# Attention phases rescheduled onto one global step clock, with the key/query preparation and the output normalisation split into stages of their own

A Trainium2 kernel in raw Bass, reviewed for correctness before it was run.

## The reference

~~~python
import numpy as np
import jax
import jax.numpy as jnp
def _softmax(x, axis=-1):
    return jax.nn.softmax(x, axis=axis)
def _gelu(x):
    return jax.nn.gelu(x, approximate=True)
def _silu(x):
    return jax.nn.silu(x)
def _sigmoid(x):
    return jax.nn.sigmoid(x)
def _layernorm(x, axis=-1, eps=1e-05):
    m = jnp.mean(x, axis=axis, keepdims=True)
    v = jnp.var(x, axis=axis, keepdims=True)
    return (x - m) / jnp.sqrt(v + eps)
def _scatter_add(tgt, idx, src, axis=0):
    return tgt.at[idx].add(src)
def _segment_sum(src, seg, n):
    return jax.ops.segment_sum(src, seg, n)
kernel_name = 'mk_adaln_d2_jaxref_r8_0a9a56'
def setup_inputs(seed: int=0):
    np.random.seed(seed)
    _w = jnp.asarray
    def _L0_attn_setup():
        import jax, jax.numpy as jnp
        import numpy as np
        B, T, D, H = (2, 256, 128, 16)
        key = jax.random.key(seed)
        k0, k1, k2, k3 = jax.random.split(key, 4)
        s = 0.02
        return {'x': jax.random.normal(k0, (B, T, D), dtype=jnp.float32), 'Wqkv': jax.random.normal(k1, (3 * D, D), dtype=jnp.float32) * s, 'Wout': jax.random.normal(k2, (D, D), dtype=jnp.float32) * s, 'bout': jax.random.normal(k3, (D,), dtype=jnp.float32) * s}
    _L0_attn_in = _L0_attn_setup()
    def _L0_ffn_setup():
        import jax, jax.numpy as jnp
        import numpy as np
        B, T, D, F, E = (2, 128, 128, 512, 8)
        EPS = 1e-06
        key = jax.random.key(seed)
        k = jax.random.split(key, 5)
        scale = 0.02
        return {'x': jax.random.normal(k[0], (B, T, D), dtype=jnp.float32), 'rms_w': jnp.ones((D,), dtype=jnp.float32), 'gate_w': jax.random.normal(k[1], (E, D), dtype=jnp.float32) * scale, 'W1': jax.random.normal(k[2], (E, D, F), dtype=jnp.float32) * scale, 'b1': jnp.zeros((E, F), dtype=jnp.float32), 'W2': jax.random.normal(k[3], (E, F, D), dtype=jnp.float32) * scale, 'b2': jnp.zeros((E, D), dtype=jnp.float32)}
    _L0_ffn_in = _L0_ffn_setup()
    _L0_c = _w((lambda *s: np.random.randn(*s).astype(np.float32) * 0.05)(4, 128))
    _L0_wmod = _w((lambda *s: np.random.randn(*s).astype(np.float32) * 0.05)(128, 6 * 128) * 128 ** (-0.5))
    def _L1_attn_setup():
        import jax, jax.numpy as jnp
        import numpy as np
        B, S, H, NH, P = (1, 256, 128, 16, 2)
        D = H // NH
        SCALE = 1.0 / np.sqrt(D).astype(np.float32)
        def _lin(x, W, b):
            return x @ W + b
        def _split_heads(x):
            return x.reshape(*x.shape[:-2], x.shape[-2], NH, D).swapaxes(-3, -2)
        def _merge_heads(x):
            return x.swapaxes(-3, -2).reshape(*x.shape[:-3], x.shape[-2], H)
        key = jax.random.key(seed)
        ks = jax.random.split(key, 20)
        w = lambda k, i, o: jax.random.normal(k, (i, o), jnp.float32) * 0.02
        inp = {'hidden_states': jax.random.normal(ks[0], (B, S, H), jnp.float32), 'past_states': jax.random.normal(ks[1], (P, B, S, H), jnp.float32), 'Wq': w(ks[2], H, H), 'bq': jnp.zeros((H,), jnp.float32), 'Wk': w(ks[3], H, H), 'bk': jnp.zeros((H,), jnp.float32), 'Wv': w(ks[4], H, H), 'bv': jnp.zeros((H,), jnp.float32), 'Wo': w(ks[5], H, H), 'bo': jnp.zeros((H,), jnp.float32), 'Wrq': w(ks[6], H, H), 'brq': jnp.zeros((H,), jnp.float32), 'Wrk': w(ks[7], H, H), 'brk': jnp.zeros((H,), jnp.float32), 'Wrv': w(ks[8], H, H), 'brv': jnp.zeros((H,), jnp.float32), 'Wg': w(ks[9], 2 * H, H), 'bg': jnp.zeros((H,), jnp.float32)}
        return inp
    _L1_attn_in = _L1_attn_setup()
    def _L1_ffn_setup():
        import jax, jax.numpy as jnp
        import numpy as np
        B, T, D, F, E, TOP_K = (2, 256, 128, 512, 8, 2)
        INIT = 0.02
        key = jax.random.key(seed)
        k0, k1, k2, k3, k4 = jax.random.split(key, 5)
        x = jax.random.normal(k0, (B, T, D), dtype=jnp.float32)
        Wg = jax.random.normal(k1, (D, E), dtype=jnp.float32) * INIT
        W1 = jax.random.normal(k2, (E, D, F), dtype=jnp.float32) * INIT
        W3 = jax.random.normal(k3, (E, D, F), dtype=jnp.float32) * INIT
        W2 = jax.random.normal(k4, (E, F, D), dtype=jnp.float32) * INIT
        return {'x': x, 'Wg': Wg, 'W1': W1, 'W3': W3, 'W2': W2}
    _L1_ffn_in = _L1_ffn_setup()
    _L1_c = _w((lambda *s: np.random.randn(*s).astype(np.float32) * 0.05)(4, 128))
    _L1_wmod = _w((lambda *s: np.random.randn(*s).astype(np.float32) * 0.05)(128, 6 * 128) * 128 ** (-0.5))
    _d = {'L0_attn_x': _L0_attn_in['x'], 'L0_attn_Wqkv': _L0_attn_in['Wqkv'], 'L0_attn_Wout': _L0_attn_in['Wout'], 'L0_attn_bout': _L0_attn_in['bout'], 'L0_ffn_rms_w': _L0_ffn_in['rms_w'], 'L0_ffn_gate_w': _L0_ffn_in['gate_w'], 'L0_ffn_W1': _L0_ffn_in['W1'], 'L0_ffn_b1': _L0_ffn_in['b1'], 'L0_ffn_W2': _L0_ffn_in['W2'], 'L0_ffn_b2': _L0_ffn_in['b2'], 'L0_c': _L0_c, 'L0_wmod': _L0_wmod, 'L1_attn_past_states': _L1_attn_in['past_states'], 'L1_attn_Wq': _L1_attn_in['Wq'], 'L1_attn_bq': _L1_attn_in['bq'], 'L1_attn_Wk': _L1_attn_in['Wk'], 'L1_attn_bk': _L1_attn_in['bk'], 'L1_attn_Wv': _L1_attn_in['Wv'], 'L1_attn_bv': _L1_attn_in['bv'], 'L1_attn_Wo': _L1_attn_in['Wo'], 'L1_attn_bo': _L1_attn_in['bo'], 'L1_attn_Wrq': _L1_attn_in['Wrq'], 'L1_attn_brq': _L1_attn_in['brq'], 'L1_attn_Wrk': _L1_attn_in['Wrk'], 'L1_attn_brk': _L1_attn_in['brk'], 'L1_attn_Wrv': _L1_attn_in['Wrv'], 'L1_attn_brv': _L1_attn_in['brv'], 'L1_attn_Wg': _L1_attn_in['Wg'], 'L1_attn_bg': _L1_attn_in['bg'], 'L1_ffn_Wg': _L1_ffn_in['Wg'], 'L1_ffn_W1': _L1_ffn_in['W1'], 'L1_ffn_W3': _L1_ffn_in['W3'], 'L1_ffn_W2': _L1_ffn_in['W2'], 'L1_c': _L1_c, 'L1_wmod': _L1_wmod}
    _x0 = _d['L0_attn_x']
    _d['L0_attn_x'] = jax.random.normal(jax.random.fold_in(jax.random.key(seed), 1), (4, 512, 128), dtype=_x0.dtype)
    del _x0
    return _d
def reference(L0_attn_x, L0_attn_Wqkv, L0_attn_Wout, L0_attn_bout, L0_ffn_rms_w, L0_ffn_gate_w, L0_ffn_W1, L0_ffn_b1, L0_ffn_W2, L0_ffn_b2, L0_c, L0_wmod, L1_attn_past_states, L1_attn_Wq, L1_attn_bq, L1_attn_Wk, L1_attn_bk, L1_attn_Wv, L1_attn_bv, L1_attn_Wo, L1_attn_bo, L1_attn_Wrq, L1_attn_brq, L1_attn_Wrk, L1_attn_brk, L1_attn_Wrv, L1_attn_brv, L1_attn_Wg, L1_attn_bg, L1_ffn_Wg, L1_ffn_W1, L1_ffn_W3, L1_ffn_W2, L1_c, L1_wmod):
    def _L0_attn_ref(x, Wqkv, Wout, bout):
        import jax, jax.numpy as jnp
        import numpy as np
        B, T, D, H = (2, 256, 128, 16)
        b, t, d = x.shape
        h = H
        dh = d // h
        qkv = x @ Wqkv.T
        q, k, v = jnp.split(qkv, 3, axis=-1)
        def merge_heads(z):
            return z.reshape(b, t, h, dh).transpose(0, 2, 1, 3)
        q, k, v = map(merge_heads, (q, k, v))
        scale = dh ** (-0.5)
        dots = jnp.einsum('bhid,bhjd->bhij', q, k) * scale
        causal_mask = jnp.triu(jnp.ones((t, t), dtype=bool), 1)
        dots = jnp.where(causal_mask, -jnp.inf, dots)
        attn = jax.nn.softmax(dots, axis=-1)
        out = jnp.einsum('bhij,bhjd->bhid', attn, v)
        out = out.transpose(0, 2, 1, 3).reshape(b, t, d)
        return out @ Wout.T + bout
    def _L0_ffn_ref(x, rms_w, gate_w, W1, b1, W2, b2):
        import jax, jax.numpy as jnp
        import numpy as np
        B, T, D, F, E = (2, 128, 128, 512, 8)
        EPS = 1e-06
        ms = jnp.mean(x * x, axis=-1, keepdims=True)
        xn = x * jax.lax.rsqrt(ms + EPS) * rms_w
        logits = jnp.einsum('btd,ed->bte', xn, gate_w)
        scores = jax.nn.softmax(logits, axis=-1)
        top1_idx = jnp.argmax(scores, axis=-1)
        top1_score = jnp.max(scores, axis=-1)
        out = jnp.zeros_like(xn)
        for e in range(E):
            h = jax.nn.silu(jnp.einsum('btd,df->btf', xn, W1[e]) + b1[e])
            ye = jnp.einsum('btf,fd->btd', h, W2[e]) + b2[e]
            out = jnp.where((top1_idx == e)[..., None], ye, out)
        return out * top1_score[..., None]
    def _L1_attn_ref(hidden_states, past_states, Wq, bq, Wk, bk, Wv, bv, Wo, bo, Wrq, brq, Wrk, brk, Wrv, brv, Wg, bg):
        import jax, jax.numpy as jnp
        import numpy as np
        B, S, H, NH, P = (1, 256, 128, 16, 2)
        D = H // NH
        SCALE = 1.0 / np.sqrt(D).astype(np.float32)
        def _lin(x, W, b):
            return x @ W + b
        def _split_heads(x):
            return x.reshape(*x.shape[:-2], x.shape[-2], NH, D).swapaxes(-3, -2)
        def _merge_heads(x):
            return x.swapaxes(-3, -2).reshape(*x.shape[:-3], x.shape[-2], H)
        q = _split_heads(_lin(hidden_states, Wq, bq))
        k = _split_heads(_lin(hidden_states, Wk, bk))
        v = _split_heads(_lin(hidden_states, Wv, bv))
        scores = jnp.einsum('bhsd,bhtd->bhst', q, k) * SCALE
        attn = jax.nn.softmax(scores, axis=-1)
        ctx = jnp.einsum('bhst,bhtd->bhsd', attn, v)
        output = _lin(_merge_heads(ctx), Wo, bo)
        rq = _split_heads(_lin(output, Wrq, brq))
        rk = _split_heads(_lin(past_states, Wrk, brk))
        rv = _split_heads(_lin(past_states, Wrv, brv))
        rscores = jnp.einsum('bhsd,pbhtd->pbhst', rq, rk) * SCALE
        rattn = jax.nn.softmax(rscores, axis=-1)
        rctx = jnp.einsum('pbhst,pbhtd->pbhsd', rattn, rv)
        recursive_output = _merge_heads(rctx).mean(axis=0)
        gate = jax.nn.sigmoid(_lin(jnp.concatenate([output, recursive_output], axis=-1), Wg, bg))
        output = output * (1.0 - gate) + recursive_output * gate
        return output
    def _L1_ffn_ref(x, Wg, W1, W3, W2):
        import jax, jax.numpy as jnp
        import numpy as np
        B, T, D, F, E, TOP_K = (2, 256, 128, 512, 8, 2)
        INIT = 0.02
        Bb, Tt, Dd = x.shape
        xf = x.reshape(-1, Dd)
        logits = xf @ Wg
        top_v, top_i = jax.lax.top_k(logits, TOP_K)
        top_w = jax.nn.softmax(top_v, axis=-1)
        h1 = jnp.einsum('nd,edf->enf', xf, W1)
        h3 = jnp.einsum('nd,edf->enf', xf, W3)
        y = jnp.einsum('enf,efd->end', jax.nn.silu(h1) * h3, W2)
        y = jnp.transpose(y, (1, 0, 2))
        sel = jnp.take_along_axis(y, top_i[:, :, None], axis=1)
        out = jnp.sum(sel * top_w[:, :, None], axis=1)
        return out.reshape(Bb, Tt, Dd)
    x = L0_attn_x
    mod = (_silu(L0_c) @ L0_wmod).reshape(L0_c.shape[0], 6, 1, -1)
    sa, ca, ga, sb, cb, gb = (mod[:, 0], mod[:, 1], mod[:, 2], mod[:, 3], mod[:, 4], mod[:, 5])
    ga = (2 * (ga >= 0) - 1) * jnp.maximum(jnp.abs(ga), 0.25)
    gb = (2 * (gb >= 0) - 1) * jnp.maximum(jnp.abs(gb), 0.25)
    h = _layernorm(x, axis=-1) * (1 + ca) + sa
    x = x + ga * _L0_attn_ref(h, L0_attn_Wqkv, L0_attn_Wout, L0_attn_bout)
    h = _layernorm(x, axis=-1) * (1 + cb) + sb
    x = x + gb * _L0_ffn_ref(h, L0_ffn_rms_w, L0_ffn_gate_w, L0_ffn_W1, L0_ffn_b1, L0_ffn_W2, L0_ffn_b2)
    mod = (_silu(L1_c) @ L1_wmod).reshape(L1_c.shape[0], 6, 1, -1)
    sa, ca, ga, sb, cb, gb = (mod[:, 0], mod[:, 1], mod[:, 2], mod[:, 3], mod[:, 4], mod[:, 5])
    ga = (2 * (ga >= 0) - 1) * jnp.maximum(jnp.abs(ga), 0.25)
    gb = (2 * (gb >= 0) - 1) * jnp.maximum(jnp.abs(gb), 0.25)
    h = _layernorm(x, axis=-1) * (1 + ca) + sa
    x = x + ga * _L1_attn_ref(h, L1_attn_past_states, L1_attn_Wq, L1_attn_bq, L1_attn_Wk, L1_attn_bk, L1_attn_Wv, L1_attn_bv, L1_attn_Wo, L1_attn_bo, L1_attn_Wrq, L1_attn_brq, L1_attn_Wrk, L1_attn_brk, L1_attn_Wrv, L1_attn_brv, L1_attn_Wg, L1_attn_bg)
    h = _layernorm(x, axis=-1) * (1 + cb) + sb
    x = x + gb * _L1_ffn_ref(h, L1_ffn_Wg, L1_ffn_W1, L1_ffn_W3, L1_ffn_W2)
    return x
_drawn_inputs = setup_inputs
def setup_inputs(seed=0):
    import zlib
    import numpy as np
    out = dict(_drawn_inputs(seed))
    spreads = {'L0_ffn_rms_w': (1.0, 0.6),
     'L0_ffn_b1': (0.0, 0.8),
     'L0_ffn_b2': (0.0, 0.8),
     'L1_attn_bq': (0.0, 0.8),
     'L1_attn_bk': (0.0, 0.8),
     'L1_attn_bv': (0.0, 0.8),
     'L1_attn_bo': (0.0, 0.678),
     'L1_attn_brq': (0.0, 0.8),
     'L1_attn_brk': (0.0, 0.8),
     'L1_attn_brv': (0.0, 0.616),
     'L1_attn_bg': (0.0, 0.8)}
    factors = {'L0_attn_Wqkv': 8.0,
     'L0_attn_Wout': 8.0,
     'L0_attn_bout': 8.0,
     'L0_ffn_gate_w': 8.0,
     'L0_ffn_W1': 8.0,
     'L0_ffn_W2': 8.0,
     'L0_c': 7.614,
     'L0_wmod': 8.0,
     'L1_attn_past_states': 8.0,
     'L1_attn_Wq': 8.0,
     'L1_attn_Wk': 8.0,
     'L1_attn_Wv': 8.0,
     'L1_attn_Wo': 8.0,
     'L1_attn_Wrq': 8.0,
     'L1_attn_Wrk': 8.0,
     'L1_attn_Wrv': 8.0,
     'L1_attn_Wg': 8.0,
     'L1_ffn_Wg': 8.0,
     'L1_ffn_W1': 8.0,
     'L1_ffn_W3': 8.0,
     'L1_ffn_W2': 8.0,
     'L1_c': 2.999,
     'L1_wmod': 3.061}
    for name, (base, spread) in spreads.items():
        noise = np.random.default_rng([zlib.crc32(name.encode()), seed]).standard_normal(out[name].shape)
        drawn = base * np.exp(spread * noise) if base else spread * noise
        out[name] = jnp.asarray(drawn.astype(out[name].dtype))
    for name, factor in factors.items():
        out[name] = (out[name] * factor).astype(out[name].dtype)
    return out
~~~

## The kernel before

This version passed the check below.

Parts that the change does not touch are left out, as marked.

~~~python
from contextlib import ExitStack
import concourse.bass as bass
from concourse import mybir
F32 = mybir.dt.float32
F32R = mybir.dt.float32r
BF16 = mybir.dt.bfloat16
I32 = mybir.dt.int32
U32 = mybir.dt.uint32
ALU = mybir.AluOpType
ACT = mybir.ActivationFunctionType
AX = mybir.AxisListType
NB, NT, D, H, DH = 4, 16, 128, 16, 8
F, E = 512, 8
SCALE = DH ** -0.5
HI = -4096
QKW = 1040
def call(method, *args, **kw):
    return method, args, kw
class Queues:
    ENGINES = ("pe", "dve", "act", "pool", "sp")
    def __init__(self, nc, ctx):
        self.nc, self.ctx = nc, ctx
        self.items = {e: [] for e in self.ENGINES}
        self.sems = {e: ctx.enter_context(nc.semaphore("s_" + e)) for e in self.ENGINES}
        self.count = {}
    def put(self, eng, fn, *waits, sig=True):
        if sig:
            self.count[eng] = self.count.get(eng, 0) + 1
        self.items[eng].append((flat(waits), fn, eng if sig else None, 1))
        return (eng, self.count.get(eng, 0))
    def dma(self, eng, sem, fn, *waits):
        if sem not in self.sems:
            self.sems[sem] = self.ctx.enter_context(self.nc.semaphore("d_" + sem))
        self.count[sem] = self.count.get(sem, 0) + 16
        self.items[eng].append((flat(waits), fn, sem, 16))
        return (sem, self.count[sem])
    def now(self, *engs):
        return [(e, self.count[e]) for e in engs if self.count.get(e)]
    def emit(self, name, eng):
        seen = {}
        for waits, fn, sem, k in self.items[name]:
            need = {}
            for s, v in waits:
                need[s] = max(need.get(s, 0), v)
            for s, v in need.items():
                if seen.get(s, 0) < v:
                    eng.wait_ge(self.sems[s], v)
                    seen[s] = v
            if fn is None:
                continue
            method, args, kw = fn
            ins = method(*args, **kw)
            if sem is not None:
                ins.then_inc(self.sems[sem], k)
def flat(waits):
    out = []
    for w in waits:
        if isinstance(w, list):
            out += flat(w)
        elif w is not None:
            out.append(w)
    return out
def drive(*gens):
    gens = [g for g in gens if g is not None]
    while gens:
        for g in list(gens):
            try:
                next(g)
            except StopIteration:
                gens.remove(g)
def program(nc, d):
    with ExitStack() as ctx:
        Q = Queues(nc, ctx)
        base = (nc.sbuf_base + 63) // 64 * 64
        top = [base]
        def at(name, shape, dt, off):
            return nc.alloc_sbuf_tensor_at(name, shape, dt, offset=off)
        def sb(name, shape, dt=F32):
            n = 4 if dt != BF16 else 2
            for s in shape[1:]:
                n *= s
            off = top[0]
            top[0] = (off + n + 63) // 64 * 64
            return at(name, shape, dt, off)
        def ps(name, n):
            return ctx.enter_context(nc.psum_tensor(name, [128, n], F32))
        misc = ps("misc", 512)
        pv = ps("pv", 512)
# ... lines 89 to 99 left out
        modT = [sb(f"modT{l}", [128, 6, 4]) for l in range(2)]
        modB = [[sb(f"modB{l}{b}", [128, 512 - 256 * l]) for b in range(NB)] for l in range(2)]
        sgn = sb("sgn", [128, 256])
        wqkv = [sb(f"wqkv{l}", [128, 384]) for l in range(2)]
# ... lines 104 to 126 left out
        QK = [sb(f"QK{i}", [128, 4, QKW]) for i in range(2)]
        Va = [sb(f"Va{i}", [128, 4, H, 32]) for i in range(2)]
        Kbd = [sb(f"Kbd{i}", [128, 4, 512], F32R) for i in range(3)]
        Ksb = [sb(f"Ksb{i}", [128, 512], F32R) for i in range(2)]
        Qa = [sb(f"Qa{i}", [128, 512], F32R) for i in range(2)]
        Qb = [sb(f"Qb{i}", [128, 512], F32R) for i in range(2)]
        Et = [sb(f"Et{i}", [128, 2, 512]) for i in range(4)]
        PVs = [sb(f"PVs{i}", [128, 512]) for i in range(2)]
        M = [sb(f"M{i}", [128, 4, 4, 2]) for i in range(2)]
        R = sb("R", [128, 4, 4])
# ... lines 137 to 143 left out
        RV = sb("RV", [128, 4, H, 32])
# ... lines 145 to 197 left out
        S = {"misc": [], "pv": [], "mx": [[], []], "st": [[], []], "E": [[] for _ in range(4)],
# ... lines 199 to 204 left out
        def dve(fn, *w):
            return Q.put("dve", fn, *w)
        def act(fn, *w):
            return Q.put("act", fn, *w)
        def pool(fn, *w):
# ... lines 210 to 221 left out
        def modulation(l):
# ... lines 223 to 231 left out
            for b in range(NB):
# ... lines 233 to 244 left out
                if l == 0:
                    t_modB[l][b] = dve(call(nc.vector.tensor_scalar, m[:, 384:512], m[:, 384:512], 1.0, None,
                                                                      ALU.add), s)
                yield
        drive(modulation(0))
        drive(modulation(1))
        done = Q.now("pe")
        load("w1", W1[:, :, :], d["L0W1"].rearrange("e p f -> p e f"), done)
        load("w2", W2[:, :, :, :].rearrange("p e c n -> p (e c) n"),
             d["L0W2"].rearrange("e (c p) n -> p (e c) n", p=128), done)
        def ln_stats(waits, eps):
            tok = []
            for t in range(NT):
                tok.append(dve(call(nc.vector.bn_stats, stats[:, t, :], x[:, t, :]), waits(t)))
            for t in range(NT):
                a = dve(call(nc.vector.bn_aggr, mv[:, t, :], stats[:, t, :]), tok[t], S.get("mv"))
            a = dve(call(nc.vector.tensor_scalar, rstd[:, :, :], mv[:, :, 1:2], eps, None, ALU.add), a)
            a = act(call(nc.scalar.activation, rstd[:, :, :], rstd[:, :, :], ACT.Sqrt), a)
            return dve(call(nc.vector.reciprocal, rstd[:, :, :], rstd[:, :, :]), a)
        def split_q(buf, src, n, waits):
            q = QK[buf]
            def v(o):
                return q[:, 0:n, 0:512].rearrange("p t (h r) -> p t h r", r=32)[:, :, :, o:o + 8]
            s = src.rearrange("p (t h r) -> p t h r", t=n, r=8)
            a = []
            for t in range(n):
                h = dve(call(nc.vector.tensor_scalar, v(0)[:, t].bitcast(I32), s[:, t].bitcast(I32), HI, None,
                                                       ALU.bitwise_and), waits)
                a.append(dve(call(nc.vector.tensor_tensor, v(8)[:, t], s[:, t], v(0)[:, t], ALU.subtract), h))
            c = pool(call(nc.gpsimd.tensor_copy, v(16), v(0)), h, waits)
            z = pool(call(nc.gpsimd.memset, v(24)[:, :, :, 0:4], 0.0), waits)
            return a[-1], [a[-1], c, z]
        def prep_qkv(l, b, k, lnt):
            buf = k % 2
            a = None
            for t in range(4):
                n = 4 * b + t
                a = dve(call(nc.vector.tensor_scalar, xh[:, t * 128:(t + 1) * 128], x[:, n, :], mv[:, n, 0:1],
                                                            rstd[:, n, :], ALU.subtract, ALU.mult), lnt, S["xh"])
            yield
            tok = transposes(lambda t: xh[:, t * 128:(t + 1) * 128], 4, a)
            S["xh"] = [tok]
            a = dve(call(nc.vector.tensor_scalar, hT[:, :], misc[:, :], modT[l][:, 1, b:b + 1], modT[l][:, 0, b:b + 1],
                                              ALU.mult, ALU.add), tok, t_modT[l], S["hT"])
            S["misc"] = [a]
            yield
            q, v = QK[buf], Va[buf]
            for t in range(4):
                w = S["misc"]
# ... lines 294 to 298 left out
                def qk(o, t=t):
                    return q[:, t, :].rearrange("p (two n) -> p two n", two=2)[:, :, 0:512] \
                        .rearrange("p two (h r) -> p two h r", r=32)[:, :, :, o:o + 8]
                s = misc[:, 0:256].rearrange("p (two h r) -> p two h r", two=2, r=8)
                h = dve(call(nc.vector.tensor_scalar, qk(0).bitcast(I32), s.bitcast(I32), HI, None,
                                                              ALU.bitwise_and), tok, S["QK"][buf])
                lo = dve(call(nc.vector.tensor_tensor, qk(8), s, qk(0), ALU.subtract), h)
                vv = dve(call(nc.vector.tensor_copy,
                    v[:, t, :, 0:8], misc[:, 256:384].rearrange("p (h r) -> p h r", r=8)), tok, S["V"][buf])
                S["misc"] = [lo, vv]
                yield
            S["hT"] = [tok]
            q4 = q[:, :, 0:512].rearrange("p t (h r) -> p t h r", r=32)
            k4 = q[:, :, 512:1024].rearrange("p t (h r) -> p t h r", r=32)
            c = pool(call(nc.gpsimd.tensor_copy, q4[:, :, :, 16:24], q4[:, :, :, 0:8]), h, S["QK"][buf])
            c = pool(call(nc.gpsimd.tensor_copy, k4[:, :, :, 0:8], k4[:, :, :, 8:16]), h, S["QK"][buf])
            c = pool(call(nc.gpsimd.memset, q4[:, :, :, 24:28], 0.0), S["QK"][buf])
            S["QK"][buf] = [lo, c]
            S["V"][buf] = [vv]
            S["rdy", k] = [lo, c, vv]
        units = []
        def kprep(u):
            kind, k, b, g = units[u]
            if kind == "rec":
                return None
            q, i, i3 = QK[k % 2], u % 2, u % 3
            tok = transposes(lambda t: q[:, t, 512 + g * 128:512 + (g + 1) * 128], 4, S["rdy", k])
            S["QK"][k % 2].append(tok)
            a = act(call(nc.scalar.activation, Ksb[i][:, :], misc[:, :], ACT.Copy), tok, S["Ksb"][i])
            S["misc"] = [a]
            for j in range(4):
                r = slice(32 * j, 32 * j + 32)
                t = Q.dma("sp", f"kbd{i3}", call(nc.sync.dma_start, Kbd[i3][r, j, :].bitcast(F32), Ksb[i][r, :].bitcast(F32)),
                          a, S["Kbd"][i3])
            S["Ksb"][i] = [t]
            S["kbd", u] = t
        def front(u):
            kind, k, b, g = units[u]
            i = u % 2
            rec, causal = kind == "rec", kind == "L0"
            q = QK[k % 2]
            qt = [q[:, t, g * 128:(g + 1) * 128] for t in range(4)]
            tok = transposes(lambda t: qt[t], 4, S["rdy", k])
            a = act(call(nc.scalar.activation, Qa[i][:, :], misc[:, :], ACT.Copy), tok, S["Qa"][i])
            S["misc"] = [a]
            yield
            kb = RKbd[:, g] if rec else Kbd[u % 3]
            kt = S["rkbd"] if rec else S["kbd", u]
            red = None
            for t in range(4):
                n = 128 * (t + 1) if causal else 512
                for j in range(4):
                    m = mx[S["mi"] % 2]
                    free = S["mx"][S["mi"] % 2]
                    tok = pe(call(nc.tensor.matmul,
                        m[:, 0:n], Qa[i][:, t * 128:(t + 1) * 128], kb[:, j, 0:n], start=True, stop=True),
                        free, a, kt, sig=not causal)
                    if causal:
                        tok = pe(call(nc.tensor.matmul, m[:, n - 128:n], identb[:, :], maskb[:, :],
                                                              start=False, stop=True, skip_group_check=True),
                                 t_idb, t_mkb, sig=True)
                    if rec:
                        red = dve(call(nc.vector.tensor_reduce,
                            M[i][:, t, j, :], m[:, :].rearrange("p (two n) -> p two n", two=2), AX.X, ALU.max),
                            tok, S["M"][i])
                    else:
                        red = dve(call(nc.vector.tensor_reduce,
                            M[i][:, t, j, 0:1], m[:, 0:n], AX.X, ALU.max), tok, S["M"][i])
                    S["mx"][S["mi"] % 2] = [red]
                    S["mi"] += 1
                    if j % 2:
                        yield
                if t == 1 and u + 1 < len(units) and S.get(("rdy", units[u + 1][1])) is not None:
                    kprep(u + 1)
            S["Qa"][i] = [tok]
            npp = 2 if rec else 1
            for p in range(npp):
                mc = q[:, :, g * 128:(g + 1) * 128].rearrange("p t (j r) -> p t j r", r=32)
                def col(c, mc=mc, p=p):
                    return mc[:, :, :, 24 + 2 * p + c]
                mp = M[i][:, :, :, p]
                h = dve(call(nc.vector.tensor_scalar, col(0).bitcast(I32), mp.bitcast(I32), HI, None,
                                                                  ALU.bitwise_and), red, S["rdy", k])
                lo = dve(call(nc.vector.tensor_tensor, col(1), mp, col(0), ALU.subtract), h)
            S["M"][i] = [lo]
            yield
            tok = transposes(lambda t: qt[t], 4, lo)
            S["QK"][k % 2].append(tok)
            a = act(call(nc.scalar.activation, Qb[i][:, :], misc[:, :], ACT.Copy), tok, S["Qb"][i])
            S["misc"] = [a]
            S["qb", u] = a
        def back(u):
            kind, k, b, g = units[u]
            i = u % 2
            rec, causal = kind == "rec", kind == "L0"
            v = RV if rec else Va[k % 2]
            vt = S["rv"] if rec else S["rdy", k]
            kb = RKbd[:, g] if rec else Kbd[u % 3]
            pend = None
            pvt = None
            def do_pv(c, es, q0):
                tok = None
                first = c == 0 or (rec and c == 2)
                last = c == 3 or (rec and c == 1)
                for j in range(4):
                    et, ei = es[j // 2]
                    tok = pe(call(nc.tensor.matmul,
                        pv[32 * j:32 * j + 32, q0:512], v[:, c, 4 * g + j, :], Et[ei][:, j % 2, q0:512],
                        start=first, stop=last, skip_group_check=True), et, vt, S["pv"] if first else None,
                        sig=(j % 2 == 1))
                    if j % 2:
                        S["E"][ei] = [tok]
                return tok
            def finish(p, tok):
                a = act(call(nc.scalar.activation, PVs[p][:, :], pv[:, :], ACT.Copy), tok, S["PVs"][p])
                S["pv"] = [a]
                tok = transposes(lambda t: PVs[p][:, t * 128:(t + 1) * 128], 4, a)
                S["PVs"][p] = [tok]
                m4 = misc[:, :].rearrange("p (t j r) -> p t j r", t=4, r=32)
                r = dve(call(nc.vector.reciprocal, R[:, :, :], m4[:, :, :, 8]), tok, S["R"])
                o = Ot[k % 4][:, :, 32 * g:32 * g + 32].rearrange("p t (j r) -> p t j r", r=8)
                tmp = Otmp[:, :, :].rearrange("p t (j r) -> p t j r", r=8)
                second = rec and p == 1
                dst = tmp if second else o
                r1 = R[:, :, :].unsqueeze(3).broadcast_to([128, 4, 4, 8])
                a = dve(call(nc.vector.tensor_tensor, dst, m4[:, :, :, 0:8], r1, ALU.mult), r, S["Ot"][k % 4])
                S["R"] = [a]
                S["misc"] = [a]
                if second:
                    a = dve(call(nc.vector.tensor_tensor, o, o, tmp, ALU.add), a)
                S["o", k, g] = a
            for c in range(4):
                q0 = 128 * c if causal else 0
                es = []
                for pr in range(2):
                    si, ei = S["si"] % 2, S["ei"] % 4
                    S["si"] += 1
                    S["ei"] += 1
                    for jj in range(2):
                        j = 2 * pr + jj
                        last = jj == 1 and not causal
                        tok = pe(call(nc.tensor.matmul,
                            st[si][:, jj * 512 + q0:jj * 512 + 512], kb[:, j, c * 128:(c + 1) * 128], Qb[i][:, q0:512],
                            start=True, stop=True), S["st"][si], S["qb", u], sig=last)
                        if causal:
                            tok = pe(call(nc.tensor.matmul,
                                st[si][:, jj * 512 + q0:jj * 512 + q0 + 128], maskb[:, :], identb[:, :],
                                start=False, stop=True, skip_group_check=True), sig=(jj == 1))
                    a = act(call(nc.scalar.activation,
                        Et[ei][:, :, q0:512], st[si][:, :].rearrange("p (j n) -> p j n", j=2)[:, :, q0:512],
                        ACT.Exp, scale=SCALE), tok, S["E"][ei])
                    S["st"][si] = [a]
                    es.append((a, ei))
                    yield
                if c == 3:
                    S["Qb"][i] = [tok]
                    if not rec:
                        S["Kbd"][u % 3] = [tok]
                if pend is not None:
                    pvt = do_pv(*pend)
                    if rec and pend[0] == 1:
                        finish(0, pvt)
                pend = (c, es, q0)
            yield
            pvt = do_pv(*pend)
            if not rec:
                S["V"][k % 2].append(pvt)
            yield
            finish(1 if rec else i, pvt)
        def all_of(k):
            return [S["o", k, g] for g in range(4)]
        def residual(l, b, src, w, which):
            gm = modB[l][b][:, which * 128:(which + 1) * 128].unsqueeze(1).broadcast_to([128, 4, 128])
            tmp = oT[:, :].rearrange("p (t n) -> p t n", t=4)
            a = dve(call(nc.vector.tensor_tensor, tmp, src.rearrange("p (t n) -> p t n", t=4), gm, ALU.mult),
                    w, t_modB[l][b])
            xx = x[:, 4 * b:4 * b + 4, :]
            return a, dve(call(nc.vector.tensor_tensor, xx, xx, tmp, ALU.add), a)
        def project(lhs, wt, bias, waits, bw):
            for t in range(4):
                sl = slice(t * 128, (t + 1) * 128)
                pe(call(nc.tensor.matmul, misc[:, sl], ones1[:, :], bias[:, :], start=True, stop=False),
                   S["misc"], t_ones, bw)
                for n, (lt, w) in enumerate(zip(lhs, wt)):
                    tok = pe(call(nc.tensor.matmul, misc[:, sl], lt[:, sl], w, start=False,
                                                                        stop=(n == len(lhs) - 1)),
                             waits, sig=(t == 3 and n == len(lhs) - 1))
            return tok
        def epi0(b, k):
            o = Ot[k % 4]
            tok = transposes(lambda t: o[:, t, :], 4, all_of(k))
            S["Ot"][k % 4] = [tok]
            a = act(call(nc.scalar.activation, oT[:, :], misc[:, :], ACT.Copy), tok, S["oT"])
            S["misc"] = [a]
            yield
            tok = project([oT], [wo[0][:, :]], bo[0], [a, ld["wo0"]], ld["bo0"])
            a, z = residual(0, b, misc[:, :], [tok], 0)
            S["misc"] = [a]
            S["oT"] = [z]
            S["x", b] = z
        def epi_self(b, k, k2):
            o, p = Ot[k % 4], b % 2
            tok = transposes(lambda t: o[:, t, :], 4, all_of(k))
            S["Ot"][k % 4] = [tok]
            a = act(call(nc.scalar.activation, oT[:, :], misc[:, :], ACT.Copy), tok, S["oT"])
            S["misc"] = [a]
            yield
            tok = project([oT], [wo[1][:, :]], bo[1], [a, ld["wo1"]], ld["bo1"])
            S["oT"] = [tok]
            a = act(call(nc.scalar.activation, outs[p][:, :], misc[:, :], ACT.Copy), tok, S["outs"][p])
            S["misc"] = [a]
            yield
            tok = transposes(lambda t: outs[p][:, t * 128:(t + 1) * 128], 4, a)
            a2 = act(call(nc.scalar.activation, outT[p][:, :], misc[:, :], ACT.Copy), tok, S["outT"][p])
            S["misc"] = [a2]
            S["out", b] = [a, a2]
            yield
            tok = project([outT[p]], [wrq[:, :]], brq, [a2, ld["wrq"]], ld["brq"])
            a, r = split_q(k2 % 2, misc[:, :], 4, [tok] + S["QK"][k2 % 2])
            S["misc"] = [a]
            S["QK"][k2 % 2] = list(r)
            S["rdy", k2] = r
        def epi_rec(b, k):
            o, p = Ot[k % 4], b % 2
            tok = transposes(lambda t: o[:, t, :], 4, all_of(k))
            a = act(call(nc.scalar.activation, oT[:, :], misc[:, :], ACT.Copy, scale=0.5), tok, S["oT"])
            S["misc"] = [a]
            yield
            tok = project([outT[p], oT], [wg[:, 0, :], wg[:, 1, :]], bg, [a, S["out", b], ld["wg"]], ld["bg"])
            S["outT"][p] = [tok]
            a = act(call(nc.scalar.activation, oT[:, :], misc[:, :], ACT.Tanh, scale=0.5), tok)
            S["misc"] = [a]
            yield
            a = dve(call(nc.vector.tensor_scalar, oT[:, :], oT[:, :], 0.5, 0.5, ALU.mult, ALU.add), a)
            of = o[:, :, :].rearrange("p t n -> p (t n)")
            m = dve(call(nc.vector.scalar_tensor_tensor, of, of, 0.5, outs[p][:, :], ALU.mult, ALU.subtract),
                    all_of(k), S["out", b], tok)
            a = pool(call(nc.gpsimd.tensor_tensor, oT[:, :], oT[:, :], of, ALU.mult), a, m)
            S["Ot"][k % 4] = [a]
            a = pool(call(nc.gpsimd.tensor_tensor, oT[:, :], oT[:, :], outs[p][:, :], ALU.add), a)
            S["outs"][p] = [a]
            yield
            a, z = residual(1, b, oT[:, :], [a], 0)
            S["oT"] = [z]
            S["x", b] = z
        def pairs(extra):
            n = len(units)
            for u in range(n + 1):
                ex = extra.get(u, [])
                if u < n and ("kbd", u) not in S and units[u][0] != "rec":
                    kprep(u)
                drive(front(u) if u < n else None, back(u - 1) if u else None, *ex)
        lnt = ln_stats(lambda t: ld[f"x{t // 4}"], 1e-5)
        units[:] = [("L0", b, b, g) for b in range(NB) for g in range(4)]
        drive(prep_qkv(0, 0, 0, lnt))
        extra = {}
        for b in range(NB):
            if b + 1 < NB:
                extra.setdefault(4 * b + 1, []).append(prep_qkv(0, b + 1, b + 1, lnt))
            if b + 1 < NB:
                extra.setdefault(4 * b + 6, []).append(epi0(b, b))
        pairs(extra)
        drive(epi0(3, 3))
        def ffn(l):
            every = Q.now("pe", "dve", "act", "pool", "sp")
            lnt = ln_stats(lambda t: [S["x", b] for b in range(NB)], 1e-5)
            a = None
            for n in range(NT):
                a = dve(call(nc.vector.tensor_scalar, fh[:, n, :], x[:, n, :], mv[:, n, 0:1], rstd[:, n, :],
                                                       ALU.subtract, ALU.mult), lnt, every)
            S["mv"] = [a]
            if l == 0:
                for b in range(NB):
                    f4 = fh[:, 4 * b:4 * b + 4, :]
                    cb = modB[l][b][:, 384:512].unsqueeze(1).broadcast_to([128, 4, 128])
                    sbm = modB[l][b][:, 256:384].unsqueeze(1).broadcast_to([128, 4, 128])
                    a = dve(call(nc.vector.tensor_tensor, f4, f4, cb, ALU.mult), a, t_modB[l][b])
                    a = dve(call(nc.vector.tensor_tensor, f4, f4, sbm, ALU.add), a)
                m = []
                f = None
                for n in range(NT):
                    f = act(call(nc.scalar.activation, fsq[:, :], fh[:, n, :], ACT.Square,
                                                        accum_out=ms[:, n:n + 1]), a, every, f)
                f = dve(call(nc.vector.tensor_scalar, ms[:, :], ms[:, :], 1.0 / D, 1e-6, ALU.mult, ALU.add), f)
                f = act(call(nc.scalar.activation, ms[:, :], ms[:, :], ACT.Sqrt), f)
                f = dve(call(nc.vector.reciprocal, ms[:, :], ms[:, :]), f)
                for n in range(NT):
                    a = dve(call(nc.vector.tensor_scalar, fh[:, n, :], fh[:, n, :], ms[:, n:n + 1], None, ALU.mult), f)
            for b in range(NB):
                tok = transposes(lambda t, b=b: fh[:, 4 * b + t, :], 4, a)
                dst = xnT[:, b * 512:(b + 1) * 512]
                if l == 0:
                    z = dve(call(nc.vector.tensor_scalar, dst, misc[:, :], rmsw[:, 0:1], None, ALU.mult),
                            tok, ld["rms"])
                else:
                    z = dve(call(nc.vector.tensor_scalar,
                        dst, misc[:, :], modT[1][:, 5, b:b + 1], modT[1][:, 4, b:b + 1], ALU.mult, ALU.add), tok)
# ... lines 596 to 608 left out
            def col(t, i):
                return t[:, :, i:i + 1].broadcast_to([128, NT, E])
            g = dve(call(nc.vector.tensor_tensor, wgt[:, :, :], io, col(ixf, 0), ALU.is_equal), g, ld["iota"])
            if l == 0:
                h = dve(call(nc.vector.tensor_tensor, ex[:, :, :], lg[:, :, :], col(mx8, 0), ALU.subtract), g)
                h = act(call(nc.scalar.activation, ex[:, :, :], ex[:, :, :], ACT.Exp), h)
                h = dve(call(nc.vector.tensor_reduce, sm[:, :], ex[:, :, :], AX.X, ALU.add), h)
                h = dve(call(nc.vector.reciprocal, sm[:, :], sm[:, :]), h)
                s1 = sm[:, :].unsqueeze(2).broadcast_to([128, NT, E])
                wt = dve(call(nc.vector.tensor_tensor, wgt[:, :, :], wgt[:, :, :], s1, ALU.mult), h)
            else:
                h = dve(call(nc.vector.tensor_tensor, oh2[:, :, :], io, col(ixf, 1), ALU.is_equal), g)
                h = dve(call(nc.vector.tensor_tensor, sm[:, :], mx8[:, :, 1], mx8[:, :, 0], ALU.subtract), h)
                h = act(call(nc.scalar.activation, sm[:, :], sm[:, :], ACT.Exp), h)
                s1 = sm[:, :].unsqueeze(2).broadcast_to([128, NT, E])
                i = dve(call(nc.vector.tensor_tensor, oh2[:, :, :], oh2[:, :, :], s1, ALU.mult), h)
# ... lines 625 to 630 left out
            bfree = [S["mx"][0], S["mx"][1]]
            sfree = [list(S["st"][0]), list(S["st"][0]), list(S["st"][1]), list(S["st"][1])]
            hfree, gfree = [[], []], [[], []]
            last = {n: az for n in range(NT)}
            it = 0
            si = 0
            for ee in range(E):
                for tb in range(NB):
                    hb = hbuf[it % 2]
                    hts = []
# ... lines 641 to 668 left out
                    for t in range(4):
# ... lines 670 to 674 left out
                        for f in range(4):
                            tok = pe(call(nc.tensor.matmul,
                                bk[:, sl], hb[:, f, sl], W2[:, ee, f, :], start=(l == 1 and f == 0), stop=(f == 3)),
                                hts, bfree[it % 2], ld["w2" if l == 0 else "l1w2"], sig=(f == 3 and t == 3))
                    hfree[it % 2] = [tok]
                    for t in range(4):
# ... lines 681 to 688 left out
            S["st"] = [sfree[0] + sfree[1], sfree[2] + sfree[3]]
            for b in range(NB):
                gm = modB[l][b][:, 128:256].unsqueeze(1).broadcast_to([128, 4, 128])
                ac = acc[:, 4 * b:4 * b + 4, :]
# ... lines 693 to 695 left out
        ffn(0)
        every = Q.now("pe", "dve", "act", "pool", "sp")
        for i in range(2):
            a = pool(call(nc.gpsimd.memset, QK[i][:, :, :], 0.0), every)
            S["QK"][i] = [pool(call(nc.gpsimd.memset,
                QK[i][:, :, 512:1024].rearrange("p t (h r) -> p t h r", r=32)[:, :, :, 24:26], -1.0), a)]
            a = pool(call(nc.gpsimd.memset, Va[i][:, :, :, :], 0.0), every)
            S["V"][i] = [pool(call(nc.gpsimd.memset, Va[i][:, :, :, 8:9], 1.0), a)]
# ... lines 704 to 708 left out
        for key in ("xh", "hT", "oT", "R"):
            S[key] = list(every)
        for key in ("Ksb", "Qa", "Qb", "PVs", "M", "outs", "outT"):
            S[key] = [list(every), list(every)]
        S["E"] = [list(every) for _ in range(4)]
        S["Ot"] = [list(every) for _ in range(4)]
        for k in [k for k in S if isinstance(k, tuple) and k[0] in ("rdy", "kbd", "qb", "o")]:
            del S[k]
        tp = Q.dma("sp", "past", call(nc.sync.dma_start,
            xh[:, :].rearrange("p (s n) -> p s n", s=4),
            d["past"].rearrange("q o (c p) n -> p (q o c) n", p=128)), every)
        tok = transposes(lambda t: xh[:, t * 128:(t + 1) * 128], 4, tp)
        S["xh"] = [tok]
        a = act(call(nc.scalar.activation, hT[:, :], misc[:, :], ACT.Copy), tok, S["hT"])
        S["misc"] = [a]
        kq = QK[1]
        k4 = kq[:, :, 512:1024].rearrange("p t (h r) -> p t h r", r=32)
        for t in range(4):
# ... lines 727 to 731 left out
            h = dve(call(nc.vector.tensor_scalar, k4[:, t, :, 8:16].bitcast(I32), s.bitcast(I32), HI, None,
                                                        ALU.bitwise_and), tok, S["QK"][1])
            lo = dve(call(nc.vector.tensor_tensor, k4[:, t, :, 16:24], s, k4[:, t, :, 8:16], ALU.subtract), h)
            vv = dve(call(nc.vector.tensor_copy, RV[:, t, :, 0:8], misc[:, 128:256].rearrange(
# ... lines 736 to 742 left out
        for g in range(4):
            tok = transposes(lambda t, g=g: kq[:, t, 512 + g * 128:512 + (g + 1) * 128], 4, lo, c)
            i = g % 2
            a = act(call(nc.scalar.activation, Ksb[i][:, :], misc[:, :], ACT.Copy), tok, S["Ksb"][i])
            S["misc"] = [a]
            for j in range(4):
                r = slice(32 * j, 32 * j + 32)
                t = Q.dma("sp", f"rkbd{i}", call(nc.sync.dma_start,
                    RKbd[r, g, j, :].bitcast(F32), Ksb[i][r, :].bitcast(F32)),
                          a, t_rk0)
            S["Ksb"][i] = [t]
        S["rkbd"] = [S["Ksb"][0][0], S["Ksb"][1][0]]
        c = pool(call(nc.gpsimd.memset, k4[:, :, :, 24:26], -1.0), tok)
        c = pool(call(nc.gpsimd.memset, k4[:, :, :, 26:28], 0.0), c)
        S["QK"][1] = [c]
        lnt = ln_stats(lambda t: [S["x", b] for b in range(NB)], 1e-5)
        seq = [("self", 0), ("self", 1), ("rec", 0), ("self", 2), ("rec", 1), ("self", 3), ("rec", 2), ("rec", 3)]
        units[:] = [(kind, k, b, g) for k, (kind, b) in enumerate(seq) for g in range(4)]
        drive(prep_qkv(1, 0, 0, lnt))
        extra = {}
        where = {s: k for k, s in enumerate(seq)}
        for k, (kind, b) in enumerate(seq):
            if k:
                ex = epi_self(b, where["self", b], k) if kind == "rec" else prep_qkv(1, b, k, lnt)
                extra.setdefault(4 * (k - 1) + 1, []).append(ex)
            if kind == "rec" and k + 1 < len(seq):
                extra.setdefault(4 * (k + 1) + 2, []).append(epi_rec(b, k))
        pairs(extra)
        drive(epi_rec(3, 7))
        every = Q.now("pe", "dve", "act", "pool", "sp")
        for key, out, src in (("l1w1", W1[:, :, :], d["L1W1"].rearrange("e p f -> p e f")),
                              ("l1w3", W3[:, :, :], d["L1W3"].rearrange("e p f -> p e f")),
                              ("l1w2", W2[:, :, :, :].rearrange("p e c n -> p (e c) n"),
                               d["L1W2"].rearrange("e (c p) n -> p (e c) n", p=128))):
            ld[key] = Q.dma("sp", "ld_" + key, call(nc.sync.dma_start, out, src), every)
        ffn(1)
        tok = None
        for b in range(NB):
            tok = Q.dma("sp", "out", call(nc.sync.dma_start,
                d["out"][b].rearrange("(t p) n -> p t n", p=128), x[:, 4 * b:4 * b + 4, :]), S["x", b])
        Q.items["sp"].append(([tok], None, None, 0))
        block = ctx.enter_context(nc.Block())
        @block.sync
        def _(e):
            Q.emit("sp", e)
        @block.gpsimd
        def _(e):
            Q.emit("pool", e)
        @block.scalar
        def _(e):
            Q.emit("act", e)
        @block.tensor
        def _(e):
# ... lines 796 to 799 left out
def kernel(**inputs):
# ... lines 801 to 804 left out
    def order(w):
        return np.ascontiguousarray(np.concatenate([w[:, 128 * i:128 * i + 128] for i in (0, 1, 2, 5, 3, 4)], axis=1))
    q = np.arange(128)
    arrays = {
# ... lines 809 to 812 left out
        "ident": np.eye(128, dtype=np.float32),
        "mask": np.where(q[None, :] > q[:, None], -1e30, 0.0).astype(np.float32),
        "iota8": np.tile(np.arange(8, dtype=np.float32), (128, 1)),
        "wqkv0": a["L0_attn_Wqkv"].T,
# ... lines 817 to 842 left out
    for name, v in arrays.items():
        host["in_" + name] = np.ascontiguousarray(v)
        aps[name] = nc.dram_tensor("in_" + name, v.shape, mybir.dt.from_np(v.dtype), kind="ExternalInput").ap()
    aps["out"] = nc.dram_tensor("out_0", (4, 512, 128), mybir.dt.float32, kind="ExternalOutput").ap()
    program(nc, aps)
    r = run(nc, [host], core_ids=[0])
    return r.results[0]["out_0"]
~~~

## The change

The change replaces the unit-by-unit `pairs` driver, which drained every generator before starting the next unit, with a continuous software pipeline. `play` starts each generator at a fixed step. Unit u prepares K at 8u, prepares Q at 8u+3, runs its max pass at 8u+5 and its exp/PV pass at 8u+17. The transpose and normalise tail becomes `finish2`, deferred through `later`, so that TensorE need not wait at once for ScalarE's PSUM copy. Projections, residuals and the next batch's QKV preparation get start steps of their own.

~~~diff
--- before.py
+++ after.py
@@ -60,15 +60,20 @@
         elif w is not None:
             out.append(w)
     return out
 def drive(*gens):
-    gens = [g for g in gens if g is not None]
-    while gens:
-        for g in list(gens):
+    play({0: list(gens)}, [])
+def play(starts, later):
+    active, n = [], 0
+    while active or later or any(k >= n for k in starts):
+        active += starts.get(n, []) + later
+        later.clear()
+        for g in list(active):
             try:
                 next(g)
             except StopIteration:
-                gens.remove(g)
+                active.remove(g)
+        n += 1
 def program(nc, d):
     with ExitStack() as ctx:
         Q = Queues(nc, ctx)
         base = (nc.sbuf_base + 63) // 64 * 64
@@ -319,9 +324,9 @@
         units = []
         def kprep(u):
             kind, k, b, g = units[u]
             if kind == "rec":
-                return None
+                return
             q, i, i3 = QK[k % 2], u % 2, u % 3
             tok = transposes(lambda t: q[:, t, 512 + g * 128:512 + (g + 1) * 128], 4, S["rdy", k])
             S["QK"][k % 2].append(tok)
             a = act(call(nc.scalar.activation, Ksb[i][:, :], misc[:, :], ACT.Copy), tok, S["Ksb"][i])
@@ -331,18 +336,23 @@
                 t = Q.dma("sp", f"kbd{i3}", call(nc.sync.dma_start, Kbd[i3][r, j, :].bitcast(F32), Ksb[i][r, :].bitcast(F32)),
                           a, S["Kbd"][i3])
             S["Ksb"][i] = [t]
             S["kbd", u] = t
+            yield
+        def qprep(u):
+            kind, k, b, g = units[u]
+            i, q = u % 2, QK[k % 2]
+            tok = transposes(lambda t: q[:, t, g * 128:(g + 1) * 128], 4, S["rdy", k])
+            S["qa", u] = act(call(nc.scalar.activation, Qa[i][:, :], misc[:, :], ACT.Copy), tok, S["Qa"][i])
+            S["misc"] = [S["qa", u]]
+            yield
         def front(u):
             kind, k, b, g = units[u]
             i = u % 2
             rec, causal = kind == "rec", kind == "L0"
             q = QK[k % 2]
             qt = [q[:, t, g * 128:(g + 1) * 128] for t in range(4)]
-            tok = transposes(lambda t: qt[t], 4, S["rdy", k])
-            a = act(call(nc.scalar.activation, Qa[i][:, :], misc[:, :], ACT.Copy), tok, S["Qa"][i])
-            S["misc"] = [a]
-            yield
+            a = S["qa", u]
             kb = RKbd[:, g] if rec else Kbd[u % 3]
             kt = S["rkbd"] if rec else S["kbd", u]
             red = None
             for t in range(4):
@@ -367,10 +377,8 @@
                     S["mx"][S["mi"] % 2] = [red]
                     S["mi"] += 1
                     if j % 2:
                         yield
-                if t == 1 and u + 1 < len(units) and S.get(("rdy", units[u + 1][1])) is not None:
-                    kprep(u + 1)
             S["Qa"][i] = [tok]
             npp = 2 if rec else 1
             for p in range(npp):
                 mc = q[:, :, g * 128:(g + 1) * 128].rearrange("p t (j r) -> p t j r", r=32)
@@ -411,15 +419,17 @@
                 return tok
             def finish(p, tok):
                 a = act(call(nc.scalar.activation, PVs[p][:, :], pv[:, :], ACT.Copy), tok, S["PVs"][p])
                 S["pv"] = [a]
+                later.append(finish2(p, a, p == 1 and rec))
+            def finish2(p, a, second):
+                yield
                 tok = transposes(lambda t: PVs[p][:, t * 128:(t + 1) * 128], 4, a)
                 S["PVs"][p] = [tok]
                 m4 = misc[:, :].rearrange("p (t j r) -> p t j r", t=4, r=32)
                 r = dve(call(nc.vector.reciprocal, R[:, :, :], m4[:, :, :, 8]), tok, S["R"])
                 o = Ot[k % 4][:, :, 32 * g:32 * g + 32].rearrange("p t (j r) -> p t j r", r=8)
                 tmp = Otmp[:, :, :].rearrange("p t (j r) -> p t j r", r=8)
-                second = rec and p == 1
                 dst = tmp if second else o
                 r1 = R[:, :, :].unsqueeze(3).broadcast_to([128, 4, 4, 8])
                 a = dve(call(nc.vector.tensor_tensor, dst, m4[:, :, :, 0:8], r1, ALU.mult), r, S["Ot"][k % 4])
                 S["R"] = [a]
@@ -462,9 +472,8 @@
             yield
             pvt = do_pv(*pend)
             if not rec:
                 S["V"][k % 2].append(pvt)
-            yield
             finish(1 if rec else i, pvt)
         def all_of(k):
             return [S["o", k, g] for g in range(4)]
         def residual(l, b, src, w, which):
@@ -540,26 +549,22 @@
             yield
             a, z = residual(1, b, oT[:, :], [a], 0)
             S["oT"] = [z]
             S["x", b] = z
-        def pairs(extra):
-            n = len(units)
-            for u in range(n + 1):
-                ex = extra.get(u, [])
-                if u < n and ("kbd", u) not in S and units[u][0] != "rec":
-                    kprep(u)
-                drive(front(u) if u < n else None, back(u - 1) if u else None, *ex)
+        later = []
+        def pipeline(prep):
+            starts = {}
+            for u in range(len(units)):
+                for at_, g in ((8 * u, kprep(u)), (8 * u + 3, qprep(u)), (8 * u + 5, front(u)), (8 * u + 17, back(u))):
+                    starts.setdefault(at_, []).append(g)
+            for step, g in prep:
+                starts.setdefault(step, []).append(g)
+            play(starts, later)
         lnt = ln_stats(lambda t: ld[f"x{t // 4}"], 1e-5)
         units[:] = [("L0", b, b, g) for b in range(NB) for g in range(4)]
         drive(prep_qkv(0, 0, 0, lnt))
-        extra = {}
-        for b in range(NB):
-            if b + 1 < NB:
-                extra.setdefault(4 * b + 1, []).append(prep_qkv(0, b + 1, b + 1, lnt))
-            if b + 1 < NB:
-                extra.setdefault(4 * b + 6, []).append(epi0(b, b))
-        pairs(extra)
-        drive(epi0(3, 3))
+        pipeline([(32 * b - 24, prep_qkv(0, b, b, lnt)) for b in range(1, NB)]
+                 + [(32 * b + 53, epi0(b, b)) for b in range(NB)])
         def ffn(l):
             every = Q.now("pe", "dve", "act", "pool", "sp")
             lnt = ln_stats(lambda t: [S["x", b] for b in range(NB)], 1e-5)
             a = None
@@ -758,18 +763,17 @@
         lnt = ln_stats(lambda t: [S["x", b] for b in range(NB)], 1e-5)
         seq = [("self", 0), ("self", 1), ("rec", 0), ("self", 2), ("rec", 1), ("self", 3), ("rec", 2), ("rec", 3)]
         units[:] = [(kind, k, b, g) for k, (kind, b) in enumerate(seq) for g in range(4)]
         drive(prep_qkv(1, 0, 0, lnt))
-        extra = {}
         where = {s: k for k, s in enumerate(seq)}
+        prep = []
         for k, (kind, b) in enumerate(seq):
             if k:
-                ex = epi_self(b, where["self", b], k) if kind == "rec" else prep_qkv(1, b, k, lnt)
-                extra.setdefault(4 * (k - 1) + 1, []).append(ex)
-            if kind == "rec" and k + 1 < len(seq):
-                extra.setdefault(4 * (k + 1) + 2, []).append(epi_rec(b, k))
-        pairs(extra)
-        drive(epi_rec(3, 7))
+                prep.append((32 * k - 10, epi_self(b, where["self", b], k)) if kind == "rec" else
+                            (32 * k - 24, prep_qkv(1, b, k, lnt)))
+            if kind == "rec":
+                prep.append((32 * k + 54, epi_rec(b, k)))
+        pipeline(prep)
         every = Q.now("pe", "dve", "act", "pool", "sp")
         for key, out, src in (("l1w1", W1[:, :, :], d["L1W1"].rearrange("e p f -> p e f")),
                               ("l1w3", W3[:, :, :], d["L1W3"].rearrange("e p f -> p e f")),
                               ("l1w2", W2[:, :, :, :].rearrange("p e c n -> p (e c) n"),
~~~

## The check

The check is the build for the chip, then a run in the instruction-level simulator with its race detector on. The run must end, and the outputs must be finite and agree with the reference within bounds. The ways it can end:

A. it passes
B. a data race: two accesses to the same memory (SBUF, PSUM or DRAM) that nothing orders, a PSUM bank conflict among them
C. a semaphore race: a wait that different increments can meet, or an increment or clear that is not ordered with a wait and can change what the wait sees
D. deadlock or hang: instructions wait on each other for ever, whether the build finds the cycle, the simulator stops, or the run times out
E. NaN or inf turns up in an output or on the way
F. wrong values: finite, but they differ from the reference by more than the check allows
G. a read of memory that was never written or still holds another tile's data, or an access out of bounds
H. the build refuses the kernel: no space, an operand or instruction that the hardware rules do not allow, or a check of the builder such as low-precision accumulation
I. the chip stops the program with an error

## The review, before the run

**Deadlock and missing keys.** Every token names an instruction already emitted, so emission order is a valid execution order and no cycle can form. `S["qa", u]` is set at 8u+3 and read at 8u+5. `S["qb", u]` is set at 8u+14 and read at 8u+17. The last `S["o", k, g]` is set at 32k+52, before `epi0` (32b+53) and `epi_rec` (32k+54). `S["rdy", k]` is ready by 32k-18, or by 32k-7 for rec.

**PSUM.**
- `misc`: each user fills it, reads it and resets `S["misc"]` within one step.
- `pv`: `finish` of unit u is at 8u+26, and the next first `do_pv` is at 8u+29, waiting on `S["pv"]`.
- `mx` and `st` carry a token per use.

**Et.** At 8u+25 the older `back(u)` runs `do_pv(2)` before `back(u+1)` takes slot 0. Safe.

**Qa, Qb, M, PVs, R, Ot.** Each release is emitted before the next writer. Qb, for instance, is freed at 8u+9 and written at 8u+14.

**Kbd.** `kprep(u)` at 8u reads `S["Kbd"][u % 3]` one step before `back(u-3)` refreshes it at 8u+1. The last reads, c=3 pr=1, are emitted at 8u ahead of kprep's transposes. The chain PE to ACT to DMA therefore orders the overwrite. The kbd semaphore rounds are ordered by the same chain.

**QK.** The last Qb transposes of k-2 are at 32k-26; `prep_qkv` writes from 32k-22 and waits on `S["QK"][buf]`. Safe.

**Va fails this test.** There are two buffers, and `back` reads `Va[k % 2]`. `prep_qkv` of batch k starts at 32k-24 and writes `v[:, t, :, 0:8]` at 32k-22 to 32k-19. The last unit of k-2 is u = 4k-5. Its `do_pv` calls fall at 8u+21, +23, +25 and +26, which is 32k-19, -17, -15 and -14.

With k=2 in L0:
- prep writes `Va[0]` at steps 42, 43, 44 and 45;
- `back(3)` (batch 0, heads 12–15) reads chunks 0 to 3 at 45, 47, 49 and 50.

The wait `S["V"][buf]` holds only tokens already appended, up to `back(2)`; `back(3)` appends its own at step 50. The new V is therefore written before the old V has been used. The old `pairs` finished every `back` of k-2 before this prep started.

This is ordered, so it should not be reported as a race. PE waits on `S["misc"] = [lo, vv]` for t=0..2 at its next instruction that writes `misc` (the next QKV matmul for t=0, the transposes of `qprep(5)` for t=1, those of `finish2` of `back(2)` for t=2), and for t=3 at the Qb transposes of `front(4)` at step 46. All four waits precede the reads, so PE reliably reads batch 2's V. Batch 1 reads batch 3's V in the same way. In L1, k=3 and k=5 overwrite `Va[1]` likewise. A quarter of the attention channels get another batch's values, multiplied by a gate of magnitude at least 0.25.

**oT fails too.** In L1, `epi_rec` of k=2 starts at 32·2+54 = 118 and `epi_self` for k=4 at 32·4-10 = 118. Both write the single `oT` and yield before `project`. The rec projection reads the self values, and the self projection reads the Tanh result. The same happens at 182.

PE is ordered through `S["misc"]`. The DVE update at step 120 follows a `front(14)` reduce that already waited on a later PE token. Again the values are wrong without an unordered pair.

**Numerics and memory.** The misplaced data is finite and initialised. Allocation, shapes and operands are unchanged.

The place that deserves the least trust is the start step 32k-24 of `prep_qkv` against the two Va buffers.

A 2%, B 9%, C 1%, D 1%, E 1%, F 84%, G 1%, H 1%, I 0%.

Forecast: F

## The result

The version gave wrong values.

~~~text
output 0 (4, 512, 128): relative error 9.628e-01 (under 2e-2 is asked for); farthest at (1, 393, 10): 9.06090259552002 for -7.88221549987793
~~~

## The repair

A later version passed the same check. Against the failing version:

~~~diff
--- before.py
+++ after.py
@@ -548,27 +548,27 @@
             S["outs"][p] = [a]
             yield
             a, z = residual(1, b, oT[:, :], [a], 0)
             S["oT"] = [z]
             S["x", b] = z
         later = []
         def pipeline(prep):
             starts = {}
             for u in range(len(units)):
-                for at_, g in ((8 * u, kprep(u)), (8 * u + 3, qprep(u)), (8 * u + 5, front(u)), (8 * u + 17, back(u))):
+                for at_, g in ((8 * u + 1, kprep(u)), (8 * u + 3, qprep(u)), (8 * u + 5, front(u)), (8 * u + 17, back(u))):
                     starts.setdefault(at_, []).append(g)
             for step, g in prep:
                 starts.setdefault(step, []).append(g)
             play(starts, later)
         lnt = ln_stats(lambda t: ld[f"x{t // 4}"], 1e-5)
         units[:] = [("L0", b, b, g) for b in range(NB) for g in range(4)]
         drive(prep_qkv(0, 0, 0, lnt))
-        pipeline([(32 * b - 24, prep_qkv(0, b, b, lnt)) for b in range(1, NB)]
+        pipeline([(32 * b - 12, prep_qkv(0, b, b, lnt)) for b in range(1, NB)]
                  + [(32 * b + 53, epi0(b, b)) for b in range(NB)])
         def ffn(l):
             every = Q.now("pe", "dve", "act", "pool", "sp")
             lnt = ln_stats(lambda t: [S["x", b] for b in range(NB)], 1e-5)
             a = None
             for n in range(NT):
                 a = dve(call(nc.vector.tensor_scalar, fh[:, n, :], x[:, n, :], mv[:, n, 0:1], rstd[:, n, :],
                                                        ALU.subtract, ALU.mult), lnt, every)
             S["mv"] = [a]
@@ -763,21 +763,21 @@
         lnt = ln_stats(lambda t: [S["x", b] for b in range(NB)], 1e-5)
         seq = [("self", 0), ("self", 1), ("rec", 0), ("self", 2), ("rec", 1), ("self", 3), ("rec", 2), ("rec", 3)]
         units[:] = [(kind, k, b, g) for k, (kind, b) in enumerate(seq) for g in range(4)]
         drive(prep_qkv(1, 0, 0, lnt))
         where = {s: k for k, s in enumerate(seq)}
         prep = []
         for k, (kind, b) in enumerate(seq):
             if k:
                 prep.append((32 * k - 10, epi_self(b, where["self", b], k)) if kind == "rec" else
-                            (32 * k - 24, prep_qkv(1, b, k, lnt)))
+                            (32 * k - 12, prep_qkv(1, b, k, lnt)))
             if kind == "rec":
-                prep.append((32 * k + 54, epi_rec(b, k)))
+                prep.append((32 * k + 58, epi_rec(b, k)))
         pipeline(prep)
         every = Q.now("pe", "dve", "act", "pool", "sp")
         for key, out, src in (("l1w1", W1[:, :, :], d["L1W1"].rearrange("e p f -> p e f")),
                               ("l1w3", W3[:, :, :], d["L1W3"].rearrange("e p f -> p e f")),
                               ("l1w2", W2[:, :, :, :].rearrange("p e c n -> p (e c) n"),
                                d["L1W2"].rearrange("e (c p) n -> p (e c) n", p=128))):
             ld[key] = Q.dma("sp", "ld_" + key, call(nc.sync.dma_start, out, src), every)
         ffn(1)
         tok = None
~~~

## Which parts matter

Each of these was run through the same check:

- only the part of the repair at lines 557 to 557 (from `for at_, g in ((8 * u, kprep(u)), (8 * u + 3, qprep(u)), (8 * u + 5, f`) of the failing version: gave wrong values, as before
- only the part of the repair at lines 565 to 565 (from `pipeline([(32 * b - 24, prep_qkv(0, b, b, lnt)) for b in range(1, NB)]`) of the failing version: gave wrong values, as before
- only the part of the repair at lines 772 to 774 (from `(32 * k - 24, prep_qkv(1, b, k, lnt)))`) of the failing version: gave wrong values, as before
- the repair without its part at lines 557 to 557 (from `for at_, g in ((8 * u, kprep(u)), (8 * u + 3, qprep(u)), (8 * u + 5, f`) of the failing version: passed the check
- the repair without its part at lines 565 to 565 (from `pipeline([(32 * b - 24, prep_qkv(0, b, b, lnt)) for b in range(1, NB)]`) of the failing version: gave wrong values, as before
- the repair without its part at lines 772 to 774 (from `(32 * k - 24, prep_qkv(1, b, k, lnt)))`) of the failing version: gave wrong values, as before

## Why

The fault is in the start steps of the new clock. Generators that share a buffer are emitted in an order that puts the next owner's write before the previous owner's read. The `S[...]` lists hold only tokens already appended, so a wait cannot cover a reader that has not been emitted yet.

**Va.** `back(u)` starts at `8 * u + 17` and reads `v[:, c, 4 * g + j, :]` in `do_pv` at 8u+21, +23, +25 and +26. `prep_qkv` for batch k started at `32 * b - 24` in L0 and `32 * k - 24` in L1. It writes `v[:, t, :, 0:8]` two to five steps later, at 32k-22 to 32k-19. The last reader of the same buffer is unit 4k-5, which reads at 32k-19, -17, -15 and -14.

For k=2 in L0 the writes fall at steps 42 to 45 and the reads of `back(3)` at 45, 47, 49 and 50. In step 45 prep stands ahead of `back(3)` in `active`. The wait `S["V"][buf]` ends at `back(2)`, because `back(3)` appends its token only at step 50.

Heads 12–15 of batch 0 are therefore multiplied by batch 2's V. Batch 1 meets batch 3's V in the same way, and in L1 k=3 and k=5 overwrite `Va[1]`. The values are finite and the accesses are ordered through `S["misc"]`, so the check reports a relative error and no race or NaN.

**oT.** In L1 `epi_rec(b, k)` at `32 * k + 54` starts on the same step as the `epi_self` of k+2 at `32 * k - 10`. This happens at step 118 (k=2 and 4) and at step 182 (k=4 and 6). Both fill the single `oT` and yield. The rec projection then reads the self values, and the self projection reads the Tanh result.

The repair moves `prep_qkv` to `32 * b - 12` and `32 * k - 12`. V is then written from 32k-10, after the last read at 32k-14, and the wait holds that reader's token. `epi_rec` moves to `32 * k + 58`, one step after `epi_self` has run its last part. These edits cure the fault: instruction order and waits again follow the data.

The runs of parts agree:
- The L0 line alone still failed, and so did the L1 part alone.
- Leaving out either one failed.
- `8 * u + 1` for `kprep` is not needed for the cure, since the repair without it passed.

The L1 part joins two edits, `32 * k - 12` and `32 * k + 58`. No run separates them. By the code each removes a different overwrite, so each is needed (not run).

The printed farthest point lies in batch 1, which overwrites of each kind reach (`Va` at k=3 in L0, `Va` at k=3 in L1, and `oT` at both steps), but that does not apportion the error among them.

## On a chip

It would do harm on a chip as well: the emitted instruction order and semaphore waits make VectorE overwrite V, and ScalarE overwrite `oT`, before TensorE reads the old contents. In this check it showed up in the comparison of the result. This rests on the code; no chip run is shown.

## The review in hindsight

The review forecast F and named both causes. The deciding step was to write the reads and writes of one buffer on the same clock: `do_pv` at "32k-19, -17, -15 and -14" against V writes at "32k-22 to 32k-19". It then checked what the wait holds: "only tokens already appended, up to `back(2)`".

It also separated wrong values from a race by following `S["misc"]` to the Qb transposes of `front(4)` at step 46. That fits the result, which reports a value error.

Its `oT` finding, a collision at 118 and again at 182, matches the `32 * k + 58` edit, though no run isolates that edit. Its judgement that `kprep` at 8u is ordered by the chain from PE to ACT to DMA is supported by the repair passing without `8 * u + 1`.

No real flaw stands out in the steps that carried the forecast.

## What to carry to other kernels

When a driver that drains each stage is replaced by fixed start steps, list for every reused buffer the step of the last read of the old contents and the step of the first new write, and compare them for every pair of trips. A wait on a list of past tokens protects only against readers emitted before it, so a writer scheduled too early passes its wait and can give ordered but wrong data, as here. Check single scratch buffers held across a yield too, and repair every such pair: here fixing the L0 part or the L1 part alone still gave wrong values.
